# A change to a kernel

A Trainium2 kernel in Tile for eight cores. Each change is traced through the code before it is run; then its result is given, and at the end why.

## The inputs

From the reference program:

~~~python
kernel_name = 'mk_adj_ffn_d2_adj_r2_130863'
~~~

The reference program's inputs, by name, type and shape, before any split over the cores:

~~~text
x: bfloat16 [128, 128, 128]
adj: bfloat16 [128, 128, 128]
L0_gnn_W_w: bfloat16 [128, 128]
L0_gnn_W_b: bfloat16 [128]
L0_gnn_a_w: bfloat16 [256]
L0_gnn_a_b: bfloat16 [1]
L0_ffn_ln_w: bfloat16 [128]
L0_ffn_ln_b: bfloat16 [128]
L0_ffn_W: bfloat16 [128, 128]
L0_ffn_b: bfloat16 [128]
L1_gnn_weight: bfloat16 [256, 128]
L1_gnn_bias: bfloat16 [128]
L1_ffn_Wr: bfloat16 [128, 8]
L1_ffn_br: bfloat16 [8]
L1_ffn_ln_g: bfloat16 [8, 128]
L1_ffn_ln_b: bfloat16 [8, 128]
L1_ffn_W1: bfloat16 [8, 128, 512]
L1_ffn_b1: bfloat16 [8, 512]
L1_ffn_W2: bfloat16 [8, 512, 128]
L1_ffn_b2: bfloat16 [8, 128]
~~~

## The kernel

This version passes the check below.

~~~python
from concourse import mybir
from concourse.masks import make_identity
F32 = mybir.dt.float32
F16 = mybir.dt.float16
BF = mybir.dt.bfloat16
A = mybir.AluOpType
F = mybir.ActivationFunctionType
ET = mybir.EngineType
X_AX = mybir.AxisListType.X
NG = 16
SIZE = (3, 3, 3, 4, 3)
NGRP = len(SIZE)
OFF = [sum(SIZE[:g]) for g in range(NGRP)]
TOK = [n * 128 for n in SIZE]
SETS = ((0, 1), (2, 3), (4,))
SET_OF = {g: i for i, s in enumerate(SETS) for g in s}
CH = {g: sum(SIZE[h] for h in SETS[SET_OF[g]] if h < g) for g in range(NGRP)}
PCS = [sum(SIZE[g] for g in s) for s in SETS]
PC = max(PCS)
TM = max(TOK)
N_IT = 30
EPS = 1e-5
PRIO = (
    {"mm": -342, "tanh": 140, "acc": -72, "silu": 575, "s1": -214, "sq": -429, "msq": -119, "s2": 170, "v": -384, "pow": -277, "tr": 139, "sn": 453, "bias": 281},
    {"mm": 107, "tanh": -78, "acc": 215, "silu": -170, "s1": 147, "sq": 326, "msq": 253, "s2": 134, "v": -365, "pow": -446, "tr": 250, "sn": 93, "bias": 194},
    {"mm": 30, "tanh": 453, "acc": -423, "silu": 320, "s1": 301, "sq": 293, "msq": 350, "s2": 77, "v": -336, "pow": 481, "tr": 38, "sn": -100, "bias": 753},
    {"mm": 23, "tanh": 179, "acc": 22, "silu": 43, "s1": -70, "sq": 333, "msq": 67, "s2": -173, "v": 307, "pow": -61, "tr": -105, "sn": -147, "bias": 305},
    {"mm": 32, "tanh": 365, "acc": -31, "silu": 171, "s1": 75, "sq": -28, "msq": 410, "s2": 173, "v": 204, "pow": 340, "tr": 48, "sn": 342, "bias": 105},
)
BIAS = ("PE", "PE", "DVE", "PE", "PE")
STAGGER = 800
COST = {"mm": ("PE", 0, .513), "tanh": ("ACT", 52, .832), "acc": ("PE", 0, .513), "silu": ("ACT", 52, .832), "s1": ("PE", 0, .1953125),
        "sq": ("DVE", 68, .521), "msq": ("ACT", 54, 0), "s2": ("PE", 0, .1953125), "v": ("DVE", 73, 0), "pow": ("POOL", 346, 1.25),
        "tr": ("PE", 0, .513), "sn": ("DVE", 68, .521), "bias": ("PE", 0, .513)}
DEPS = {"mm": (), "tanh": (("mm", 197),), "acc": (("tanh", 174),), "silu": (("acc", 197),), "s1": (("silu", 190),), "sq": (("silu", 152),),
        "msq": (("s1", 237),), "s2": (("sq", 165),), "v": (("s2", 251), ("msq", 152)), "pow": (("v", 155),), "tr": (("pow", 106),),
        "sn": (("tr", 197),), "bias": (("silu", None),)}
ALLOC = {"s1": "Q1", "s2": "Q2", "tr": "PR"}
FREE = {"msq": "Q1", "v": "Q2", "sn": "PR"}
class Plan:
    LAT = {"PE": 220, "ACT": 175, "DVE": 155, "POOL": 115}
    SLOTS = {"PR": 1, "Q1": 1, "Q2": 1}
    GIVE = {"PR": 149, "Q1": 174, "Q2": 165}
    def __init__(self, mm, tr):
        self.mm, self.tr, self.ops = mm, tr, []
    def op(self, eng, dur, fn, deps, rel=0, alloc=None, free=None, urgent=False, lazy=False, pr=0):
        deps = [d if isinstance(d, tuple) else (d, 0 if d["eng"] == eng == "PE" else self.LAT[d["eng"]]) for d in deps]
        o = {"lazy": lazy, "eng": eng, "dur": dur, "fn": fn, "deps": deps, "rel": rel, "alloc": alloc, "free": free, "urgent": urgent,
             "pr": pr, "tail": 0, "id": len(self.ops), "next": [], "wait": len(deps)}
        self.ops.append(o)
        for d, lat in deps:
            d["next"].append((o, lat))
        return o
    def run(self):
        for o in reversed(self.ops):
            o["tail"] += o["dur"] + (1e6 if o["urgent"] else 0)
            for d, lat in o["deps"]:
                d["tail"] = max(d["tail"], o["tail"] + lat)
        free_at = {e: 0 for e in self.LAT}
        slots = {k: [0] * n for k, n in self.SLOTS.items()}
        ready, out = [o for o in self.ops if not o["wait"]], []
        while ready:
            cand = []
            for o in ready:
                t = max(free_at[o["eng"]], o["rel"])
                if o["alloc"] is not None:
                    if not slots[o["alloc"]]:
                        continue
                    t = max(t, min(slots[o["alloc"]]))
                cand.append((t + o["pr"], -o["tail"], o["id"], t, o))
            _, _, _, t, o = min(c for c in cand if not c[4]["lazy"] or not any(
                d[4]["eng"] == c[4]["eng"] and not d[4]["lazy"] and d[3] < c[3] + c[4]["dur"] for d in cand))
            ready.remove(o)
            o["start"], o["end"] = t, t + o["dur"]
            free_at[o["eng"]] = o["end"]
            if o["alloc"] is not None:
                slots[o["alloc"]].remove(min(slots[o["alloc"]]))
            if o["free"] is not None:
                slots[o["free"]].append(o["end"] + self.GIVE[o["free"]])
            out.append((t, o["fn"]))
            for n, lat in o["next"]:
                n["rel"] = max(n["rel"], o["end"] + lat)
                n["wait"] -= 1
                if not n["wait"]:
                    ready.append(n)
        assert len(out) == len(self.ops)
        return out
def input_shard_spec():
    return {
        "x": (("core_a", "core_b", "hbm"), None, None),
        "adj": (("core_a", "core_b", "hbm"), None, None),
    }
def kernel(tc, ins, outs):
    nc = tc.nc
    out = outs[0]
    with (
        tc.sbuf_pool(name="const", bufs=1) as cp,
        tc.sbuf_pool(name="big", bufs=1) as bp,
        tc.sbuf_pool(name="work", bufs=7) as wp,
        tc.sbuf_pool(name="small", bufs=8) as sp,
        tc.psum_pool(name="pr", bufs=1) as pr,
    ):
        py_cm = tc.psum_pool(name="py", bufs=1)
        py = py_cm.__enter__()
        pq_cm = tc.psum_pool(name="pq", bufs=1)
        pq = pq_cm.__enter__()
        everything = {ET.PE, ET.Activation, ET.DVE, ET.Pool}
        id32 = cp.tile([128, 128], F32, name="id32")
        make_identity(nc, id32[:])
        xb = bp.tile([128, NG, 128], BF, name="xb")
        ab = bp.tile([128, NG, 128], BF, name="ab")
        def load(eng, name, shape, ap):
            t = cp.tile(shape, BF, name="l_" + name)
            eng.dma_start(out=t[:], in_=ap)
            return t
        for g in range(4):
            gs = slice(g * 4, (g + 1) * 4)
            nc.sync.dma_start(out=xb[:, gs, :], in_=ins["x"][gs, :, :].rearrange("g n d -> n g d"))
            nc.sync.dma_start(out=ab[:, gs, :], in_=ins["adj"][gs, :, :].rearrange("g n d -> n g d"))
        q = nc.scalar
        ww = load(q, "ww", [128, 128], ins["L0_gnn_W_w"][:, :])
        a2 = load(q, "a2", [128, 1], ins["L0_gnn_a_w"][128:256].rearrange("(p o) -> p o", o=1))
        wb = load(q, "wb", [128, 1], ins["L0_gnn_W_b"][:].rearrange("(p o) -> p o", o=1))
        q = nc.sync
        fw = load(q, "fw", [128, 128], ins["L0_ffn_W"][:, :])
        flw = load(q, "flw", [128, 128], ins["L0_ffn_ln_w"][:].partition_broadcast(128))
        flb = load(q, "flb", [128, 128], ins["L0_ffn_ln_b"][:].partition_broadcast(128))
        fb = load(q, "fb", [128, 1], ins["L0_ffn_b"][:].rearrange("(p o) -> p o", o=1))
        q = nc.sync
        lng = load(q, "lng", [128, 8], ins["L1_ffn_ln_g"][:, :].rearrange("e d -> d e"))
        lnb = load(q, "lnb", [128, 8], ins["L1_ffn_ln_b"][:, :].rearrange("e d -> d e"))
        w1 = load(q, "w1", [128, 8, 512], ins["L1_ffn_W1"][:, :, :].rearrange("e d h -> d e h"))
        gw = load(q, "gw", [128, 2, 128], ins["L1_gnn_weight"][:, :].rearrange("(k d) f -> d k f", k=2))
        wr = load(q, "wr", [128, 8], ins["L1_ffn_Wr"][:, :])
        br_bc = load(q, "br", [128, 8], ins["L1_ffn_br"][:].partition_broadcast(128))
        b1 = load(q, "b1", [128, 8 * 512], ins["L1_ffn_b1"][:, :].flatten().partition_broadcast(128))
        w2 = load(q, "w2", [128, 8, 4, 128], ins["L1_ffn_W2"][:, :, :].rearrange("e (c h) d -> h e c d", c=4))
        gbrow = cp.tile([128, 128], BF, name="gbrow")
        nc.gpsimd.memset(gbrow[:], 0.0)
        q.dma_start(out=gbrow[0:1, :], in_=ins["L1_gnn_bias"][:].rearrange("(o p) -> o p", o=1))
        b2sel = cp.tile([PC * 8, PC, 128], BF, name="b2sel")
        nc.gpsimd.memset(b2sel[:], 0.0)
        for c in range(PC):
            q.dma_start(out=b2sel[8 * c:8 * c + 8, c, :], in_=ins["L1_ffn_b2"][:, :])
        idb = cp.tile([128, 128], BF, name="idb")
        nc.vector.tensor_copy(idb[:], id32[:])
        idh = cp.tile([128, 128], F16, name="idh")
        nc.vector.tensor_copy(idh[:], id32[:])
        id001 = cp.tile([128, 128], F16, name="id001")
        nc.vector.tensor_scalar(id001[:], id32[:], 0.01, None, A.mult)
        cmh = cp.tile([128, 128], F16, name="cmh")
        nc.vector.tensor_scalar(cmh[:], id32[:], -1.0 / 128, None, A.add)
        def const(name, shape, dt, val):
            t = cp.tile(shape, dt, name=name)
            nc.gpsimd.memset(t[:], val)
            return t
        meanh = const("meanh", [128, 1], F16, 1.0 / 128)
        meanb = const("meanb", [128, 1], BF, 1.0 / 128)
        mhalf = const("mhalf", [128, PC], F32, -0.5)
        onesh = const("onesh", [128, TM], F16, 1.0)
        Y = [py.tile([128, 512], F32, name="Y%d" % g) for g in range(NGRP)]
        def centre_free(src, name):
            m = cp.tile([128, 1], F32, name=name + "m")
            nc.vector.tensor_reduce(m[:], src, X_AX, A.add)
            nc.vector.tensor_scalar(m[:], m[:], -1.0 / 128, None, A.mult)
            o = cp.tile([128, 128], F32, name=name)
            nc.vector.tensor_scalar(o[:], src, m[:, 0:1], None, A.add)
            return o
        gat_w = cp.tile([128, 129], F16, name="gat_w")
        wbf = cp.tile([128, 1], F32, name="wbf")
        tmp = {}
        def prep_gat0():
            tmp["wc"] = centre_free(ww[:], "wc")
            tmp["a2"] = cp.tile([128, 1], F32, name="a2f")
            nc.vector.tensor_copy(tmp["a2"][:], a2[:])
            nc.vector.tensor_copy(wbf[:], wb[:])
        def prep_gat1():
            nc.tensor.matmul(Y[4][:, 0:128], tmp["wc"][:], id32[:], start=True, stop=True)
            nc.tensor.matmul(Y[4][:, 128:129], tmp["wc"][:], tmp["a2"][:], start=True, stop=True)
        def prep_gat2():
            nc.vector.tensor_copy(gat_w[:], Y[4][:, 0:129])
        ffn_w = cp.tile([128, 128], F16, name="ffn_w")
        fbrow = cp.tile([128, 128], F16, name="fbrow")
        nc.gpsimd.memset(fbrow[:], 0.0)
        def prep_ffn0():
            tmp["wl"] = cp.tile([128, 128], F32, name="wl")
            nc.gpsimd.tensor_tensor(tmp["wl"][:], fw[:], flw[:], A.mult)
            tmp["wlb"] = cp.tile([128, 128], F32, name="wlb")
            nc.gpsimd.tensor_tensor(tmp["wlb"][:], fw[:], flb[:], A.mult)
        def prep_ffn1():
            tmp["wlc"] = centre_free(tmp["wl"][:], "wlc")
            b = tmp["b"] = cp.tile([128, 1], F32, name="fbias")
            nc.vector.tensor_reduce(b[:], tmp["wlb"][:], X_AX, A.add)
            nc.vector.tensor_tensor(b[:], b[:], fb[:], A.add)
        def prep_ffn2():
            p = tmp["p"] = pr.tile([128, 512], F32, name="PR")
            nc.tensor.matmul(p[:, 0:128], tmp["wlc"][:], id32[:], start=True, stop=True)
            nc.tensor.matmul(p[0:1, 128:256], tmp["b"][:], id32[:], start=True, stop=True)
        def prep_ffn3():
            nc.scalar.copy(ffn_w[:], tmp["p"][:, 0:128])
            nc.scalar.copy(fbrow[0:1, :], tmp["p"][0:1, 128:256])
        gnn_w = cp.tile([128, 256], F16, name="gnn_w")
        wrh = cp.tile([128, 8], F16, name="wrh")
        def prep_gnn0():
            p = tmp["p"] = pr.tile([128, 512], F32, name="PR")
            nc.tensor.matmul(p[:, 0:256], cmh[:], gw[:].rearrange("p k f -> p (k f)"), start=True, stop=True)
            nc.tensor.matmul(p[:, 256:264], cmh[:], wr[:], start=True, stop=True)
        def prep_gnn1():
            nc.scalar.copy(gnn_w[:], tmp["p"][:, 0:256])
            nc.scalar.copy(wrh[:], tmp["p"][:, 256:264])
        w1h = cp.tile([128, 8, 512], F16, name="w1h")
        lsub = cp.tile([128, 8], F32, name="lsub")
        lngf = cp.tile([128, 8], F32, name="lngf")
        me = cp.tile([128, 8, 128], F16, name="me")
        def prep_me(e):
            if e == 0:
                nc.gpsimd.tensor_copy(lngf[:], lng[:])
                nc.gpsimd.tensor_tensor(lsub[:], lnb[:], lng[:], A.subtract)
                nc.gpsimd.tensor_scalar(lsub[:], lsub[:], 1.0 / 128, None, A.mult)
            nc.gpsimd.tensor_scalar(me[:, e, :], id32[:], lngf[:, e:e + 1], lsub[:, e:e + 1], A.mult, A.add)
        def prep_expert0(e, p):
            tmp[e] = p
            nc.tensor.matmul(p, me[:, e, :], w1[:, e, :], start=True, stop=True)
        def prep_expert1(e):
            nc.vector.scalar_tensor_tensor(w1h[:, e, :], b1[:, e * 512:(e + 1) * 512], 1.0 / 128, tmp[e], op0=A.mult, op1=A.add)
        def evac(which, dst, src):
            if which % 2 == 0:
                nc.scalar.copy(dst, src)
            else:
                nc.vector.tensor_copy(dst, src)
        def pow_half(v, dtype):
            n = v.shape[1]
            r = sp.tile([128, n], dtype, name="rs%d" % n + str(dtype))
            nc.gpsimd.tensor_tensor(r[:], v, mhalf[:, 0:n], A.pow)
            return r
        def chunk(ap, c):
            return ap[:, c * 128:(c + 1) * 128]
        def comb(ap, j):
            return ap.rearrange("p (i j) -> p j i", i=128)[:, j, :]
        def bcast(r16):
            n = r16.shape[1]
            rb = pr.tile([128, 512], F16, name="PR")
            for c in range(n):
                nc.tensor.transpose(chunk(rb[:], c), r16[:, c:c + 1].to_broadcast([128, 128]), idh[:])
            return rb[:, 0:n * 128]
        def work(g, name, dt):
            return wp.tile([128, TM], dt, name=name)[:, 0:TOK[g]]
        def scale(g, sT, rb):
            sn = work(g, "sn", F16)
            nc.vector.tensor_tensor(sn, sT, rb, A.mult)
            return sn
        def per_chunk(ap, w):
            return ap.rearrange("p (c o) -> p c o", o=1).to_broadcast([128, ap.shape[1], w])
        def dur(eng, g, f=1.0):
            return {"ACT": 54 + .832 * TOK[g], "DVE": 70 + .521 * TOK[g] * f, "POOL": 346 + 160 * SIZE[g]}[eng]
        def var_ops(plan, g, st, src, dep, logits=None, comb_too=False, sq_act=False):
            gpg = SIZE[g]
            n = 2 * gpg if comb_too else gpg
            picks = [(c, chunk) for c in range(gpg)] + ([(c, comb) for c in range(gpg)] if comb_too else [])
            def sq():
                st["sq"] = work(g, "sq", BF)
                if sq_act:
                    nc.scalar.activation(st["sq"], src, F.Square)
                else:
                    nc.vector.tensor_tensor(st["sq"], src, src, A.mult)
            def s1():
                q = st["q1"] = pq.tile([128, 128], F32, name="Q1")
                for k, (c, pick) in enumerate(picks):
                    nc.tensor.matmul(q[:, k:k + 1], pick(src, c), meanh[:], start=True, stop=True)
                if logits is not None:
                    logits[0](q)
            def msq():
                m = st["msq"] = sp.tile([128, n], F32, name="msq%d" % n)
                nc.scalar.activation(m[:], st["q1"][:, 0:n], F.Square)
                if logits is not None:
                    logits[1](st["q1"])
            def s2():
                q = st["q2"] = pq.tile([128, 128], F32, name="Q2")
                for k, (c, pick) in enumerate(picks):
                    nc.tensor.matmul(q[:, k:k + 1], pick(st["sq"], c), meanb[:], start=True, stop=True)
            def d():
                st["d"] = sp.tile([128, n], F32, name="d%d" % n)
                nc.vector.tensor_tensor(st["d"][:], st["q2"][:, 0:n], st["msq"][:], A.subtract)
            more = 30 * gpg if logits is not None else 0
            o_sq = plan.op("ACT" if sq_act else "DVE", dur("ACT" if sq_act else "DVE", g), sq, dep)
            o_s1 = plan.op("PE", 28 * n + more, s1, dep, alloc="Q1")
            o_m = plan.op("ACT", 60 + more // 2, msq, [o_s1], free="Q1")
            o_s2 = plan.op("PE", 28 * n, s2, [o_sq], alloc="Q2")
            return plan.op("DVE", 75, d, [o_s2, o_m], free="Q2")
        def clamp(g, st, key, eps):
            v = st["v" + key] = sp.tile([128, SIZE[g]], F32, name="v%s%d" % (key, SIZE[g]))
            nc.vector.tensor_scalar(v[:], st["d"][:, 0:SIZE[g]], 0.0, eps, A.max, A.add)
        XT = bp.tile([128, NG * 128], F16, name="XT")
        xT = bp.tile([128, NG * 128], F16, name="xT")
        adjT = bp.tile([128, NG, 128], BF, name="adjT")
        sn_of = {}
        def gsl(ap, g):
            return ap[:, OFF[g] * 128:OFF[g] * 128 + TOK[g]]
        def norm_ops(plan, g, dep, sq_act=False):
            st = {}
            def pw():
                st["r"] = pow_half(st["vn"][:], F16)
            def tr():
                st["rb"] = bcast(st["r"])
            def sn():
                sn_of[g] = scale(g, gsl(XT, g), st["rb"])
            o = var_ops(plan, g, st, gsl(XT, g), dep, sq_act=sq_act)
            o = plan.op("DVE", 73, lambda: clamp(g, st, "n", EPS), [o])
            o = plan.op("POOL", dur("POOL", g), pw, [o])
            o = plan.op("PE", SIZE[g] * plan.tr, tr, [o], alloc="PR")
            return plan.op("DVE", dur("DVE", g), sn, [o], free="PR")
        def gat(plan, g, t_x, t_adj, o_w):
            st = {}
            gpg, T, f0 = SIZE[g], TOK[g], OFF[g]
            Yg = Y[g][:, 0:T]
            Yc = Yg.rearrange("p (c d) -> p c d", c=gpg)
            def trx():
                for c in range(gpg):
                    nc.tensor.matmul(chunk(Yg, c), xb[:, f0 + c, :], idb[:], start=True, stop=True)
            def evx():
                nc.scalar.copy(gsl(xT, g), Yg)
            def tra():
                st["pa"] = pr.tile([128, 512], BF, name="PR")
                for c in range(gpg):
                    nc.tensor.transpose(chunk(st["pa"][:], c), ab[:, f0 + c, :], idb[:])
            def eva():
                nc.scalar.copy(adjT[:, f0:f0 + gpg, :].rearrange("p g i -> p (g i)"), st["pa"][:, 0:T])
            def ql(q):
                for c in range(gpg):
                    nc.tensor.matmul(q[:, 16 + c:17 + c], chunk(gsl(xT, g), c), gat_w[:, 128:129], start=True, stop=True)
            def qe(q):
                st["ql"] = sp.tile([128, gpg], F32, name="ql%d" % gpg)
                nc.scalar.copy(st["ql"][:], q[:, 16:16 + gpg])
            def pw():
                st["r"] = pow_half(st["vg"][:], F32)
            def hmm():
                for c in range(gpg):
                    nc.tensor.matmul(chunk(Yg, c), chunk(gsl(xT, g), c), gat_w[:, 0:128], start=True, stop=True)
            def f():
                st["f"] = sp.tile([128, gpg], F32, name="f%d" % gpg)
                nc.vector.tensor_tensor(st["f"][:], st["ql"][:], st["r"][:], A.mult)
            def E():
                st["E"] = sp.tile([128, gpg], BF, name="Eb%d" % gpg)
                nc.scalar.activation(st["E"][:], st["f"][:], F.Exp)
            def rE():
                st["rE"] = sp.tile([128, gpg], F32, name="rE%d" % gpg)
                nc.vector.tensor_tensor(st["rE"][:], st["E"][:], st["r"][:], A.mult)
            def hE():
                st["hE"] = work(g, "hE", BF).rearrange("p (c d) -> p c d", c=gpg)
                nc.vector.tensor_tensor(st["hE"], Yc, per_chunk(st["rE"][:], 128), A.mult)
            def den():
                q = st["q3"] = pq.tile([128, 128], F32, name="Q2")
                for c in range(gpg):
                    nc.tensor.matmul(q[:, c:c + 1], adjT[:, f0 + c, :], st["E"][:, c:c + 1], start=True, stop=True)
            def rd():
                st["rd"] = sp.tile([128, gpg], F32, name="rd%d" % gpg)
                nc.vector.reciprocal(st["rd"][:], st["q3"][:, 0:gpg])
            def num():
                for c in range(gpg):
                    nc.tensor.matmul(chunk(Yg, c), adjT[:, f0 + c, :], st["hE"][:, c, :], start=True, stop=True)
            def go():
                st["o"] = work(g, "go", F16).rearrange("p (c d) -> p c d", c=gpg)
                nc.vector.tensor_tensor(st["o"], Yc, per_chunk(st["rd"][:], 128), A.mult)
            def back():
                for c in range(gpg):
                    nc.tensor.matmul(chunk(Yg, c), xb[:, f0 + c, :], idb[:], start=True, stop=False)
                    nc.tensor.matmul(chunk(Yg, c), st["o"][:, c, :], idh[:], start=False, stop=True)
            def xt():
                nc.scalar.activation(gsl(XT, g), Yg, F.Identity, bias=wbf[:, 0:1])
            o_x = plan.op("PE", gpg * plan.tr, trx, [], rel=t_x)
            o_x = plan.op("ACT", dur("ACT", g), evx, [o_x])
            o_a = plan.op("PE", gpg * plan.tr, tra, [], rel=t_adj, alloc="PR")
            o_a = plan.op("ACT", dur("ACT", g), eva, [o_a], free="PR")
            o = var_ops(plan, g, st, gsl(xT, g), [o_x, o_w], (ql, qe))
            o = plan.op("DVE", 73, lambda: clamp(g, st, "g", EPS), [o])
            o_r = plan.op("POOL", dur("POOL", g), pw, [o])
            o_h = plan.op("PE", gpg * plan.tr, hmm, [o_x, o_w])
            o = plan.op("DVE", 73, f, [o_r])
            o_E = plan.op("ACT", 97, E, [o])
            o = plan.op("DVE", 73, rE, [o_E])
            o = plan.op("DVE", dur("DVE", g, 2), hE, [o, o_h])
            o_d = plan.op("PE", 140, den, [o_E, o_a], alloc="Q2")
            o_d = plan.op("DVE", 90, rd, [o_d], free="Q2")
            o = plan.op("PE", gpg * plan.tr, num, [o, o_a])
            o = plan.op("DVE", dur("DVE", g, 2), go, [o, o_d])
            o = plan.op("PE", 2 * gpg * plan.tr, back, [o])
            o = plan.op("ACT", dur("ACT", g) + 94, xt, [o])
            return norm_ops(plan, g, [o]), o_E
        st_of = {}
        def Yt(g):
            return Y[g][:, 0:TOK[g]]
        def f_bias(g, it):
            if BIAS[g] == "PE":
                nc.tensor.matmul(Yt(g), fbrow[:], onesh[:, 0:TOK[g]], start=True, stop=False)
            else:
                nc.vector.tensor_copy(Yt(g), tmp["b"][:, 0:1].to_broadcast([128, TOK[g]]))
        def f_mm(g, it):
            nc.tensor.matmul(Yt(g), cmh[:] if it == 0 else ffn_w[:], sn_of[g], start=(it == 0), stop=True,
                             skip_group_check=(it > 0 and BIAS[g] != "PE"))
        def f_tanh(g, it):
            st = st_of[g] = {}
            st["t"] = work(g, "t", F16)
            nc.scalar.activation(st["t"], Yt(g), F.Tanh)
        def f_acc(g, it):
            nc.tensor.matmul(Yt(g), id001[:], st_of[g]["t"], start=False, stop=True, skip_group_check=True)
        def f_silu(g, it):
            s = st_of[g]["s"] = work(g, "s", F16)
            nc.scalar.activation(s, Yt(g), F.Silu)
        def f_s1(g, it):
            q = st_of[g]["q1"] = pq.tile([128, 128], F32, name="Q1")
            for c in range(SIZE[g]):
                nc.tensor.matmul(q[:, c:c + 1], chunk(st_of[g]["s"], c), meanh[:], start=True, stop=True)
        def f_msq(g, it):
            m = st_of[g]["msq"] = sp.tile([128, SIZE[g]], F32, name="msq%d" % SIZE[g])
            nc.scalar.activation(m[:], st_of[g]["q1"][:, 0:SIZE[g]], F.Square)
        def f_sq(g, it):
            s = st_of[g]["s"]
            q = st_of[g]["sq"] = work(g, "sq", BF)
            nc.vector.tensor_tensor(q, s, s, A.mult)
        def f_s2(g, it):
            q = st_of[g]["q2"] = pq.tile([128, 128], F32, name="Q2")
            for c in range(SIZE[g]):
                nc.tensor.matmul(q[:, c:c + 1], chunk(st_of[g]["sq"], c), meanb[:], start=True, stop=True)
        def f_v(g, it):
            st = st_of[g]
            v = st["v"] = sp.tile([128, SIZE[g]], F32, name="v%d" % SIZE[g])
            nc.vector.scalar_tensor_tensor(v[:], st["q2"][:, 0:SIZE[g]], EPS, st["msq"][:], op0=A.add, op1=A.subtract)
        def f_pow(g, it):
            st_of[g]["r"] = pow_half(st_of[g]["v"][:], F16)
        def f_tr(g, it):
            st_of[g]["rb"] = bcast(st_of[g]["r"])
        def f_sn(g, it):
            sn_of[g] = scale(g, st_of[g]["s"], st_of[g]["rb"])
        STAGE = {"bias": f_bias, "mm": f_mm, "tanh": f_tanh, "acc": f_acc, "silu": f_silu, "s1": f_s1, "msq": f_msq,
                 "sq": f_sq, "s2": f_s2, "v": f_v, "pow": f_pow, "tr": f_tr, "sn": f_sn}
        xc_of = {}
        gate_of = {}
        gT_of = {}
        X = bp.tile([128, NG, 128], F32, name="X")
        qs_of = [bp.tile([128, n, 8], F32, name="qs%d" % p) for p, n in enumerate(PCS)]
        v1_of = [bp.tile([128, n], F32, name="v1%d" % p) for p, n in enumerate(PCS)]
        r1_of = [bp.tile([128, n], F32, name="r1%d" % p) for p, n in enumerate(PCS)]
        def mid(plan, g, o_sn, o_w):
            st = {}
            gpg, T, f0, p = SIZE[g], TOK[g], OFF[g], SET_OF[g]
            part = slice(CH[g], CH[g] + gpg)
            Yg = Yt(g)
            def mm():
                nc.tensor.matmul(Yg, ffn_w[:], sn_of[g], start=True, stop=True)
            def ev():
                nc.vector.scalar_tensor_tensor(gsl(XT, g), Yg, tmp["b"][:, 0:1], gsl(XT, g), op0=A.add, op1=A.add)
            def p2():
                for c in range(gpg):
                    nc.tensor.matmul(chunk(Yg, c), chunk(sn_of[g], c), gnn_w[:, 128:256], start=True, stop=True)
            def p2e():
                st["p2"] = work(g, "p2s", BF)
                nc.scalar.copy(st["p2"], Yg)
            def omm():
                nc.tensor.matmul(Yg, gbrow[:], onesh[:, 0:T], start=True, stop=False)
                nc.tensor.matmul(Yg, gnn_w[:, 0:128], sn_of[g], start=False, stop=False)
                for c in range(gpg):
                    nc.tensor.matmul(chunk(Yg, c), chunk(st["p2"], c), adjT[:, f0 + c, :], start=False, stop=(c == gpg - 1))
            def res():
                nc.vector.scalar_tensor_tensor(gsl(XT, g), Yg, 0.0, gsl(XT, g), op0=A.max, op1=A.add)
            def log_mm(q):
                for c in range(gpg):
                    nc.tensor.matmul(q[:, 16 + 8 * c:24 + 8 * c], comb(gsl(XT, g), c), wrh[:], start=True, stop=True)
            def log_ev(q):
                nc.scalar.copy(qs_of[p][:, part, :], q[:, 16:16 + gpg * 8].rearrange("p (c e) -> p c e", e=8))
            def v1():
                nc.vector.tensor_scalar(v1_of[p][:, part], st["d"][:, gpg:2 * gpg], 0.0, EPS, A.max, A.add)
            def pw():
                st["r12"] = pow_half(st["v12"][:], F16)
            def tr():
                st["rb"] = bcast(st["r12"])
            def sn():
                st["sn"] = scale(g, gsl(XT, g), st["rb"])
            def pc():
                nc.tensor.matmul(Yg.rearrange("p (j i) -> p j i", j=gpg), cmh[:], st["sn"].rearrange("p (i j) -> p j i", j=gpg), start=True, stop=True)
            def xcs():
                xc = xc_of[g] = bp.tile([128, T], F16, name="xc%d" % g)
                nc.scalar.activation(xc[:], Yg, F.Copy, bias=1.0, scale=(1.0 + EPS) ** -0.5)
            w = T / 512
            o_x = plan.op("PE", w * plan.mm, mm, [o_sn])
            o_x = plan.op("DVE", dur("DVE", g, 2), ev, [o_x])
            o_n = norm_ops(plan, g, [o_x], sq_act=True)
            o = plan.op("PE", w * plan.mm, p2, [o_n, o_w])
            o = plan.op("ACT", dur("ACT", g), p2e, [o])
            o = plan.op("PE", 3 * w * plan.mm, omm, [o])
            o_x = plan.op("DVE", dur("DVE", g, 2), res, [o])
            d = var_ops(plan, g, st, gsl(XT, g), [o_x], (log_mm, log_ev), True, sq_act=True)
            o = plan.op("DVE", 73, lambda: clamp(g, st, "12", EPS * EPS / (1.0 + EPS)), [d])
            q = plan.op("DVE", 73, v1, [d])
            o = o_pw = plan.op("POOL", dur("POOL", g), pw, [o])
            o = plan.op("PE", w * plan.mm, tr, [o], alloc="PR")
            o = plan.op("DVE", dur("DVE", g), sn, [o], free="PR")
            o = plan.op("PE", w * plan.mm, pc, [o])
            return plan.op("ACT", dur("ACT", g), xcs, [o]), q, o_pw
        def gate(plan, p, dep):
            st = {}
            PC = PCS[p]
            bc = lambda ap: per_chunk(ap, 8)
            new = lambda k, w=8: st.setdefault(k, sp.tile([128, PC, w] if w > 1 else [128, PC], F32, name="g%d_" % PC + k))
            tt = nc.vector.tensor_tensor
            def tr(pool):
                st["pt"] = pool.tile([128, 1024], BF, name="PR")[0:PC * 8, 0:128]
                nc.tensor.transpose(st["pt"], st["gb"][:], idb[:])
            def tre():
                gT = gT_of[p] = bp.tile([PC * 8, 128], BF, name="gT%d" % p)
                nc.vector.tensor_copy(gT[:], st["pt"])
            def fin():
                gt = gate_of[p] = bp.tile([128, PC, 8], F32, name="gate%d" % p)
                tt(gt[:], st["e1"][:], st["e2"][:], A.add)
            def cast():
                st["gb"] = sp.tile([128, PC * 8], BF, name="gb%d" % PC)
                nc.gpsimd.tensor_copy(st["gb"][:], gate_of[p][:].rearrange("p c e -> p (c e)"))
            brx = br_bc[:].rearrange("p (o e) -> p o e", o=1).to_broadcast([128, PC, 8])
            o = dep
            for eng, dur, fn in (
                ("POOL", 346 + 160 * PC, lambda: nc.gpsimd.tensor_tensor(r1_of[p][:], v1_of[p][:], mhalf[:, 0:PC], A.pow)),
                ("DVE", 135, lambda: tt(new("l")[:], qs_of[p][:], bc(r1_of[p][:]), A.mult)),
                ("DVE", 135, lambda: tt(st["l"][:], st["l"][:], brx, A.add)),
                ("DVE", 135, lambda: nc.vector.tensor_reduce(new("m1", 1)[:], st["l"][:], X_AX, A.max)),
                ("DVE", 135, lambda: tt(new("e1")[:], st["l"][:], bc(st["m1"][:]), A.is_ge)),
                ("DVE", 135, lambda: nc.vector.scalar_tensor_tensor(new("l2")[:], st["e1"][:], -1e30, st["l"][:], op0=A.mult, op1=A.add)),
                ("DVE", 135, lambda: nc.vector.tensor_reduce(new("m2", 1)[:], st["l2"][:], X_AX, A.max)),
                ("DVE", 75, lambda: tt(new("dd", 1)[:], st["m2"][:], st["m1"][:], A.subtract)),
                ("DVE", 135, lambda: tt(new("e2")[:], st["l2"][:], bc(st["m2"][:]), A.is_ge)),
                ("ACT", 97, lambda: nc.scalar.activation(new("th", 1)[:], st["dd"][:], F.Tanh, scale=0.5)),
                ("DVE", 75, lambda: nc.vector.tensor_scalar(new("wa", 1)[:], st["th"][:], -0.5, 0.5, A.mult, A.add)),
                ("DVE", 75, lambda: nc.vector.tensor_scalar(new("wb", 1)[:], st["th"][:], 0.5, 0.5, A.mult, A.add)),
                ("DVE", 135, lambda: tt(st["e1"][:], st["e1"][:], bc(st["wa"][:]), A.mult)),
                ("DVE", 135, lambda: tt(st["e2"][:], st["e2"][:], bc(st["wb"][:]), A.mult)),
                ("DVE", 135, fin),
                ("POOL", 176, cast),
            ):
                o = [plan.op(eng, dur, fn, o, pr=600 * p)]
            def both(pool):
                tr(pool)
                tre()
            return both
        def residual(g, j0, n, pool):
            p = SET_OF[g]
            pb = pool.tile([128, 512], F32, name="PR")[:, 0:n * 128].rearrange("p (j d) -> p j d", j=n)
            for j in range(n):
                nc.tensor.matmul(pb[:, j, :], comb(gsl(XT, g), j0 + j), idh[:], start=True, stop=False)
                nc.tensor.matmul(pb[:, j, :], gT_of[p][:], b2sel[0:8 * PCS[p], CH[g] + j0 + j, :], start=False, stop=True)
            xs = X[:, OFF[g] + j0:OFF[g] + j0 + n, :]
            nc.vector.tensor_tensor(xs, pb, xs, A.add)
        def warm_table(func):
            w = sp.tile([128, 1], F32, name="warm")
            nc.scalar.activation(w[:], mhalf[:, 0:1], func)
        head = Plan(427, 107)
        o_w = head.op("DVE", 800, prep_gat0, [], rel=2800)
        o_w = head.op("PE", 860, prep_gat1, [o_w])
        o_w = head.op("DVE", 200, prep_gat2, [o_w])
        arrive = ((3700, 4600), (5400, 6700), (7500, 8300), (9000, 9800), (9000, 9800))
        ends = [gat(head, g, arrive[g][0], arrive[g][1], o_w) for g in range(NGRP)]
        o = head.op("POOL", 800, prep_ffn0, [], rel=9500)
        o = head.op("DVE", 700, prep_ffn1, [o])
        o = head.op("PE", 1080, prep_ffn2, [o], alloc="PR")
        head.op("ACT", 320, prep_ffn3, [o], free="PR")
        head.op("ACT", 1400, lambda: warm_table(F.Silu), [e for _, e in ends])
        for e in range(8):
            head.op("POOL", 421 if e else 871, lambda e=e: prep_me(e), [], rel=13000, lazy=True)
        events = head.run()
        loop, prev, started = Plan(0, 0), {}, []
        for it in range(N_IT):
            for g in range(NGRP):
                for name, (eng, fix, per) in COST.items():
                    T = TOK[g]
                    deps = [(prev[d, g], lat) for d, lat in DEPS[name] if lat is not None]
                    if name == "bias":
                        deps = [(prev["silu", g], 174 if BIAS[g] == "PE" else 152)]
                        if BIAS[g] == "DVE":
                            eng, fix, per = "DVE", 68, 1.043
                    if name == "mm" and it:
                        deps += [(prev["sn", g], 149), (prev["bias", g], 0 if BIAS[g] == "PE" else 149)]
                    prev[name, g] = loop.op(eng, fix + per * T, None, deps, rel=g * STAGGER if name == "mm" else 0,
                                            alloc=ALLOC.get(name), free=FREE.get(name), pr=PRIO[g][name])
                    started.append((it, g, name, prev[name, g]))
        loop.run()
        base = max(o["end"] + 125 - g * STAGGER for g, (o, _) in enumerate(ends))
        last = {}
        late = Plan(300, 75)
        for it, g, name, o in started:
            if name == "bias" and it == N_IT - 1:
                continue
            fn = lambda name=name, g=g, it=it: STAGE[name](g, it)
            t = base + o["start"]
            if it < N_IT - 1:
                events.append((t, fn))
            else:
                last[name, g] = late.op(o["eng"], o["dur"], fn, [(last[d, g], lat) for d, lat in DEPS[name]], rel=t, alloc=ALLOC.get(name), free=FREE.get(name), urgent=True)
        end_silu = [last["silu", g] for g in range(NGRP)]
        o_w = late.op("PE", 270, prep_gnn0, [], rel=end_silu[0]["rel"], alloc="PR")
        o_w = late.op("ACT", 320, prep_gnn1, [o_w], free="PR")
        late.op("ACT", 1400, lambda: warm_table(F.Gelu), end_silu)
        ends = [mid(late, g, last["sn", g], o_w) for g in range(NGRP)]
        gate_tr = [gate(late, p, [o for g in s for o in ends[g][1:]]) for p, s in enumerate(SETS)]
        for e in range(2):
            o = late.op("PE", 300, lambda e=e: prep_expert0(e, pr.tile([128, 512], F32, name="PR")[:]), end_silu, alloc="PR", lazy=True)
            late.op("DVE", 602, lambda e=e: prep_expert1(e), [o], free="PR", lazy=True)
        events += late.run()
        with tc.manual_schedule(engines=everything):
            for _, fn in sorted(events, key=lambda z: z[0]):
                fn()
        pq_cm.__exit__(None, None, None)
        py_cm.__exit__(None, None, None)
        ph_cm = tc.psum_pool(name="ph", bufs=3, reuse_waits="tile")
        ph = ph_cm.__enter__()
        p2_cm = tc.psum_pool(name="pr2", bufs=1, reuse_waits="tile")
        pr2 = p2_cm.__enter__()
        turn = [0]
        def slot():
            turn[0] ^= 1
            return (pr, pr2)[turn[0]]
        hs_of = {}
        pieces = [(g, 0, SIZE[g]) for g in range(NGRP - 1)] + [(NGRP - 1, 0, SIZE[-1] - 1), (NGRP - 1, SIZE[-1] - 1, 1)]
        every = [bp.tile([128, 8, n * 128], BF, name="every%d" % i) for i, (_, _, n) in enumerate(pieces)]
        flat = out[:, :, :].rearrange("(r a) n d -> r (a n d)", r=8)
        def outv(g, j0, n):
            rows = flat[:, OFF[g] * 16384:(OFF[g] + SIZE[g]) * 16384].rearrange("r (p f) -> p r f", p=128)
            return rows[:, :, j0 * 128:(j0 + n) * 128]
        def up(i, e):
            g, j0, n = pieces[i]
            T = n * 128
            hs_of[(i, e)] = []
            for k in range(2):
                hp = ph.tile([128, 2, 512], F32, name="hp")
                for j in range(2):
                    hc = 2 * k + j
                    nc.tensor.matmul(hp[:, j, 0:T], w1h[:, e, hc * 128:(hc + 1) * 128], xc_of[g][:, j0 * 128:j0 * 128 + T], start=True, stop=True)
                h = wp.tile([128, 2, 512], F16, name="h")
                nc.scalar.activation(h[:, :, 0:T], hp[:, :, 0:T], F.Gelu)
                hs_of[(i, e)].append(h)
        def down(i, e):
            g, j0, n = pieces[i]
            p = SET_OF[g]
            hs = hs_of.pop((i, e))
            if e == 5 and j0 == 0 and g == SETS[p][0]:
                gate_tr[p](slot())
            if e == 6:
                residual(g, j0, n, slot())
            yp = slot().tile([128, 512], F32, name="PR")
            for j in range(n):
                for hc in range(4):
                    nc.tensor.matmul(chunk(yp[:], j), chunk(hs[hc // 2][:, hc % 2, :], j), w2[:, e, hc, :], start=(hc == 0), stop=(hc == 3))
            dst = X
            if e == 7:
                dst = bp.tile([128, n, 128], BF, name="mine%d" % i)
            for j in range(n):
                k = OFF[g] + j0 + j
                gc = gate_of[p][:, CH[g] + j0 + j, e:e + 1]
                if e == 0:
                    nc.vector.tensor_scalar(X[:, k, :], chunk(yp[:], j), gc, None, A.mult)
                    continue
                nc.vector.scalar_tensor_tensor(dst[:, j if e == 7 else k, :], chunk(yp[:], j), gc, X[:, k, :], op0=A.mult, op1=A.add)
            return dst
        def send(i, mine):
            with tc.collective(replica_groups=[list(range(8))], shared_outs=[every[i][:]], sems=1) as cc:
                (recv,) = cc.sems
                cc.remote_dma_broadcast_einops(every[i][:], mine[:].rearrange("p j d -> p (j d)"), remote_sem=recv, repeat="R p f -> S p R f")
                cc.wait_inc(recv, 16, acquire=[every[i][:]])
            nc.sync.dma_start(out=outv(*pieces[i]), in_=every[i][:])
        units = [(i, e) for i in range(len(pieces)) for e in range(8)]
        with tc.manual_schedule(engines={ET.PE, ET.Activation, ET.DVE}):
            up(*units[0])
            for i, u in enumerate(units):
                if i + 1 < len(units):
                    up(*units[i + 1])
                if i in (0, 2, 4):
                    hp = ph.tile([128, 2, 512], F32, name="hp")
                    for k in range(2):
                        prep_expert0(i + 2 + k, hp[:, k, :])
                    for k in range(2):
                        prep_expert1(i + 2 + k)
                dst = down(*u)
                if u[1] == 7:
                    send(u[0], dst)
        p2_cm.__exit__(None, None, None)
        ph_cm.__exit__(None, None, None)
~~~

## The check

Each version is built for the chip and then run in the instruction-level simulator with its race detector on. The run must end, and the outputs must be finite and agree with the reference within bounds. A version can fail by a data race, a semaphore race, a deadlock, NaN or inf, wrong values, a read of memory that it has not written, or a refusal by the build. The simulator fills memory that was never written with NaN and refuses most reads of bytes that still belong to an earlier tile. Tile gives a tile its slot at its first write; tiles of one tag take their slots in the order in which the code first writes them, while other ready work may be reordered; a deadlock over slots is found when the kernel is built. The race detector takes semaphore waits and drains, with what follows from them, as order. Queue order serves between TensorE's matmuls and transposes, except in the row-tile case below; on another engine it does not order a compute instruction's write after an earlier compute instruction's read, whatever the distance. It also counts as data races, when nothing orders them, two engines on one PSUM bank and 32-partition quadrant, reads included; two matmuls from different row tiles of one tiling mode into one bank and quadrant; and two Pool instructions in which different Q7 cores both read or both write the same 16 partitions, the cores being counted from each operand's start partition. A wait on an engine's compute instruction covers its earlier compute instructions. Most reads of SBUF or PSUM bytes last written under another tensor's name are refused, padding included.

## Change 1, to the kernel above

~~~diff
--- before.py
+++ after.py
@@ -37,6 +37,15 @@
         "sn": (("tr", 197),), "bias": (("silu", None),)}
 ALLOC = {"s1": "Q1", "s2": "Q2", "tr": "PR"}
 FREE = {"msq": "Q1", "v": "Q2", "sn": "PR"}
+HEAD_PR = (
+    15, 1120, 462, 207, 820, 588, -290, 1275, 739, 179, -213, 746, 763, 14, 633, 171, 747, 775, 506, -263, 581, 371, 694, 738, 1663,
+    -252, 560, 532, 622, 317, 572, 359, 695, 235, 301, 631, 317, 1461, 812, 395, 49, -340, 554, 274, -231, 826, 414, 860, 1044, 901,
+    260, 629, 562, 457, 715, 166, 1143, 641, 1007, 861, 536, 212, -12, 1181, -178, 102, 964, 227, 859, -256, 430, 951, 375, 190, 250,
+    -138, 810, 851, 1157, 267, 439, 434, 475, 638, 604, 960, 1160, 59, 363, 165, 493, 252, 241, -150, 747, 898, 446, 1102, 558, 1459,
+    -46, 404, 979, 145, 733, 745, 1050, 670, 849, 850, -170, 412, 715, 433, 995, 346, 758, 1160, 600, -190, 905, 1176, 1197, 938, 828,
+    790, 957, 483, 1267, 974, 70, 558, -244, 600, 105, -75, 979, 864, 142, 495, 1292, 163, 656, 742, 262, 822, 3, 812, 162, 874, 900,
+    330, 1092, -63, 87, -204, 894, 686, 576, 950, 391, 1165, 1605, 25, 852, 347, 1260, 196, 139, -25, 549,
+)
 class Plan:
     LAT = {"PE": 220, "ACT": 175, "DVE": 155, "POOL": 115}
     SLOTS = {"PR": 1, "Q1": 1, "Q2": 1}
@@ -51,7 +60,9 @@
         for d, lat in deps:
             d["next"].append((o, lat))
         return o
-    def run(self):
+    def run(self, prs=None):
+        for o, pr in zip(self.ops, prs or ()):
+            o["pr"], o["lazy"] = pr, False
         for o in reversed(self.ops):
             o["tail"] += o["dur"] + (1e6 if o["urgent"] else 0)
             for d, lat in o["deps"]:
@@ -67,7 +78,7 @@
                     if not slots[o["alloc"]]:
                         continue
                     t = max(t, min(slots[o["alloc"]]))
-                cand.append((t + o["pr"], -o["tail"], o["id"], t, o))
+                cand.append((t + o["pr"], 0 if prs else -o["tail"], o["id"], t, o))
             _, _, _, t, o = min(c for c in cand if not c[4]["lazy"] or not any(
                 d[4]["eng"] == c[4]["eng"] and not d[4]["lazy"] and d[3] < c[3] + c[4]["dur"] for d in cand))
             ready.remove(o)
@@ -308,7 +319,8 @@
             o = plan.op("DVE", 73, lambda: clamp(g, st, "n", EPS), [o])
             o = plan.op("POOL", dur("POOL", g), pw, [o])
             o = plan.op("PE", SIZE[g] * plan.tr, tr, [o], alloc="PR")
-            return plan.op("DVE", dur("DVE", g), sn, [o], free="PR")
+            o = plan.op("DVE", dur("DVE", g), sn, [o], free="PR")
+            return o
         def gat(plan, g, t_x, t_adj, o_w):
             st = {}
             gpg, T, f0 = SIZE[g], TOK[g], OFF[g]
@@ -367,7 +379,7 @@
                     nc.tensor.matmul(chunk(Yg, c), st["o"][:, c, :], idh[:], start=False, stop=True)
             def xt():
                 nc.scalar.activation(gsl(XT, g), Yg, F.Identity, bias=wbf[:, 0:1])
-            o_x = plan.op("PE", gpg * plan.tr, trx, [], rel=t_x)
+            o_x = plan.op("PE", gpg * plan.tr, trx, [o_w] if g == NGRP - 1 else [], rel=t_x)
             o_x = plan.op("ACT", dur("ACT", g), evx, [o_x])
             o_a = plan.op("PE", gpg * plan.tr, tra, [], rel=t_adj, alloc="PR")
             o_a = plan.op("ACT", dur("ACT", g), eva, [o_a], free="PR")
@@ -561,9 +573,10 @@
         o = head.op("PE", 1080, prep_ffn2, [o], alloc="PR")
         head.op("ACT", 320, prep_ffn3, [o], free="PR")
         head.op("ACT", 1400, lambda: warm_table(F.Silu), [e for _, e in ends])
+        o_me = []
         for e in range(8):
-            head.op("POOL", 421 if e else 871, lambda e=e: prep_me(e), [], rel=13000, lazy=True)
-        events = head.run()
+            o_me = [head.op("POOL", 421 if e else 871, lambda e=e: prep_me(e), o_me, rel=15000, lazy=True)]
+        events = head.run(HEAD_PR)
         loop, prev, started = Plan(0, 0), {}, []
         for it in range(N_IT):
             for g in range(NGRP):
@@ -580,6 +593,7 @@
                                             alloc=ALLOC.get(name), free=FREE.get(name), pr=PRIO[g][name])
                     started.append((it, g, name, prev[name, g]))
         loop.run()
+        print("ENDS", [o["end"] for o,_ in ends], flush=True)
         base = max(o["end"] + 125 - g * STAGGER for g, (o, _) in enumerate(ends))
         last = {}
         late = Plan(300, 75)
~~~

### Trace

1. Hunks in order.
   - `HEAD_PR`: a new tuple of priorities, plain Python.
   - `run(self, prs=None)`: overwrites `o["pr"]` and clears `lazy`.
   - Candidate key: the tail is replaced by 0 when `prs` is given.
   - `norm_ops`: returns `o` instead of the call.
   - `gat`: `trx` of group 4 gains the dependence `[o_w]`; it touches Y4's bank.
   - `prep_me`: the eight operations become a chain, rel 15000, not lazy; they touch `me`, `lsub`, `lngf` on Pool.
   - `head.run(HEAD_PR)`: a new order for all head work on tags PR, Q1, Q2.
   - `print("ENDS"...)`: host only.
   No device instruction is added. Only emission order and the time `base` change.

2. Does the tuple match the operations? Head has 3 `prep_gat` operations. Each `gat` makes 4 (trx, evx, tra, eva), 5 from `var_ops`, 13 from clamp to xt, and 9 in `norm_ops`: 31, times 5 is 155. Then 4 `prep_ffn`, 1 warm, 8 `prep_me`: 171. The rows hold 25, 25, 25, 25, 25, 26, 20: also 171. `zip` would tolerate a mismatch anyway.

3. Can the key comparison break? The tuple is `(t + pr, 0, id, t, o)`. The ids differ, so the dict is never compared. With `lazy` False everywhere the filter keeps all candidates, so `min` is never empty unless all ready work lacks a slot.

4. Can slots starve the planner? PR is taken by `tra`, `tr` and `prep_ffn2`, and given back by `eva`, `sn` and `prep_ffn3`, each needing only its taker. Q1 goes from `s1` to `msq`, again direct. Q2 goes from `s2` to `d`, and `d` also needs `msq`, hence Q1, which always drains. `den` to `rd` is direct. There is no cycle whatever the priorities, and the assertion on `len(out)` holds.

5. Does emission order still respect dependences? An operation becomes ready only at `n["wait"] == 0`, and its `rel` is at least each producer's `end + lat`. Durations are positive, so `sorted(events, ...)` emits producers first. Within one plan, keys such as `st["q1"]`, `tmp["b"]` and `sn_of[g]` therefore exist at use. Per-engine starts never go back, because `t = max(free_at, rel)`.

6. Hidden hazards on Y banks. `prep_gat1` writes `Y[4][:, 0:129]` and `prep_gat2` reads it. `trx` of group 4 overwrites columns 0:384 of the same bank. With priorities 1120 and 462 on the prep operations, could `trx` slip between them? The new `[o_w]` points at `prep_gat2`, which closes that. Within a group the chain trx, evx, hmm, hE, num, go, back, xt is explicit: `num` depends on hE, `back` on go, and `hmm` on evx since `o_x` was reassigned.

7. Head and loop plans do not know each other's slots. Could a loop `s1` on Q1 be emitted while a head Q1 tile still awaits its reader, making a queue cycle? `base` is the maximum over g of `end + 125 - g*800`, so group 4's head `sn` ends by base + 3075. Working back from it: sn 270, PE latency 220, tr 321, 115, pow 826, 155 and clamp 73 put head `d` before about base + 1000. The first loop `s1` of group 0 comes after mm 197, 197, tanh 371, 174, acc 197, 197, silu 371, 190, near base + 1900. Q1 and Q2 are drained. The first loop `tr` follows sq, s2, v and pow at about base + 3800, after every head `sn`. These bounds come from `base`, not from the chosen priorities, so the reordering cannot undo them.

8. `prep_ffn` is not tied to `base`. Could priorities 576, 950, 391, 1165 push `ffn_w`, `fbrow` or `tmp["b"]` past their use? Rel is 9500 and durations 800, 700, 1080, 320 with latencies sum to about 3500. If other ready operations do not hold them up for long, about 13000 to 15000 is plausible. For group 4, starting at 9000, the chain trx, evx, s1, msq, d, clamp, pow, f, E, rE, hE, num, go, back, xt and the norm adds about 10100 even unobstructed, so base is at least about 16000. The first user, the bias of iteration 0, comes near base + 1900, and `ffn_w` only at iteration 1. The margin is several microseconds.

9. `prep_me`: eight operations from 15000, 871 + 7·421 plus 115 each, end near 19600 or later, so they interleave with loop `pow` on Pool. They take no PSUM slot. The chain puts `lsub` and `lngf` before e = 1..7. `prep_expert0` reads `me` only after the last silu, 29 iterations later. All Pool operands start at partition 0, so the same Q7 core serves each partition; Tile supplies the waits for the in-place `lsub` update, needed because the Trainium skill says same-engine order is no completion guarantee between cores.

10. SBUF pool rotation. `sq` has 7 slots; each group has at most one live `sq`, so at most 5 live. `sn`: five from head, loop ones from base + 4000, while `mm` of group 4 is read at base + 3200. Small tags such as `msq3` have 8 slots and 8 head tiles; the ninth is a loop tile after all of them were read. No tile shape changed, so no space sum is needed.

11. `warm_table` with 1605 is emitted late, perhaps inside loop ACT work. It writes only `warm` and depends on the five `E` operations. Its position alters table loads, hence time, not values.

12. Weighing: no fault was found. The riskiest spot is group 4's `trx` on Y4 under the reshuffled order, closed by `[o_w] if g == NGRP - 1`. Next is the head-to-loop overlap of Q1, Q2 and PR, closed by the `base` line. The arithmetic is unchanged, so values should agree. The forecast is a pass; the remaining doubt is a slot rotation in an order not simulated by hand.

Verdict before the run: it passes the check (chance of passing: 90 in 100).

### Result

The version passed the check.

## Why change 1 passed

A near version read memory that it had not written, or went out of bounds:

~~~text
concourse.bass_interp.WorkerFailure: Worker process crashed during simulation: 1 (exit code 1), 2 (exit code 1), 3 (exit code 1), 4 (exit code 1), 5 (exit code 1), 6 (exit code 1), 7 (exit code 1), 8 (exit code 1)
Worker 1 raised RuntimeError: Attempt to read data for sbuf tensor lngf_202 (id: 42) accessed memory that's uninitialized
(The other workers' errors are in this exception's `raised`, and on stderr.)
~~~

From that version to this one (the hunks that bear on the fault; one other is left out):

~~~diff
--- before.py
+++ after.py
@@ -39,11 +39,11 @@
 FREE = {"msq": "Q1", "v": "Q2", "sn": "PR"}
 HEAD_PR = (
-    559, 64, 155, -157, -314, 197, 583, -23, 84, 907, -294, 590, 14, -206, 677, 621, 949, 759, 649, -126, 619, 652, 351, 918, 842, 588,
-    528, 643, 95, 1263, 167, 327, 583, 522, -191, 742, 749, 957, 384, -201, 708, 590, 780, -364, -111, 379, 674, 826, -238, 856, 659,
-    544, 870, -88, 782, -64, 724, 1177, 531, 439, 1002, 670, -125, 530, 775, 872, 759, 92, 977, 652, 70, 1110, -406, 150, -334, 1004,
-    202, 499, 871, 4, 1027, -61, 907, 948, 1263, 965, 403, 708, 356, 706, -94, 646, 169, 564, 238, 1135, 408, 799, 538, 50, 315, 298,
-    -169, 615, -101, 29, 436, 502, 578, -7, 854, 981, 434, 1162, 493, 387, 1077, 900, 716, 523, -143, 33, 358, 41, 8, 405, 315, 580,
-    482, 789, 606, 732, 1012, 90, 354, 874, 1099, -17, 1412, 1244, 77, 781, 880, -26, 682, 743, 712, 291, 427, 1037, 853, 415, 69, 731,
-    -55, -266, 998, -135, 658, 756, 966, 735, 2067, 322, 691, 70, -119, 492, 1414, 587, 478,
+    15, 1120, 462, 207, 820, 588, -290, 1275, 739, 179, -213, 746, 763, 14, 633, 171, 747, 775, 506, -263, 581, 371, 694, 738, 1663,
+    -252, 560, 532, 622, 317, 572, 359, 695, 235, 301, 631, 317, 1461, 812, 395, 49, -340, 554, 274, -231, 826, 414, 860, 1044, 901,
+    260, 629, 562, 457, 715, 166, 1143, 641, 1007, 861, 536, 212, -12, 1181, -178, 102, 964, 227, 859, -256, 430, 951, 375, 190, 250,
+    -138, 810, 851, 1157, 267, 439, 434, 475, 638, 604, 960, 1160, 59, 363, 165, 493, 252, 241, -150, 747, 898, 446, 1102, 558, 1459,
+    -46, 404, 979, 145, 733, 745, 1050, 670, 849, 850, -170, 412, 715, 433, 995, 346, 758, 1160, 600, -190, 905, 1176, 1197, 938, 828,
+    790, 957, 483, 1267, 974, 70, 558, -244, 600, 105, -75, 979, 864, 142, 495, 1292, 163, 656, 742, 262, 822, 3, 812, 162, 874, 900,
+    330, 1092, -63, 87, -204, 894, 686, 576, 950, 391, 1165, 1605, 25, 852, 347, 1260, 196, 139, -25, 549,
 )
 class Plan:
@@ -574,6 +574,7 @@
         head.op("ACT", 320, prep_ffn3, [o], free="PR")
         head.op("ACT", 1400, lambda: warm_table(F.Silu), [e for _, e in ends])
+        o_me = []
         for e in range(8):
-            head.op("POOL", 421 if e else 871, lambda e=e: prep_me(e), [], rel=13000, lazy=True)
+            o_me = [head.op("POOL", 421 if e else 871, lambda e=e: prep_me(e), o_me, rel=15000, lazy=True)]
         events = head.run(HEAD_PR)
         loop, prev, started = Plan(0, 0), {}, []
~~~

The weakest place is `prep_me`. Only `e == 0` writes `lngf` and `lsub`; every `e` reads both in `nc.gpsimd.tensor_scalar(me[:, e, :], ...)`. The planner orders only the edges it is given.

In the near version the eight operations had `[]` as dependences and `rel=13000`, and `o["pr"], o["lazy"] = pr, False` gave each its own priority. The last eight numbers are 322, 691, 70, -119, 492, 1414, 587, 478. All eight share the same `t` on Pool, so `e=3` (-119) and `e=2` (70) are emitted before `e=0` (322). `lngf` is then read before any write, as the message says of `lngf_202`.

In this version `o_me = [head.op(..., o_me, rel=15000, lazy=True)]` chains the eight. The edge is needed: the new numbers are 25, 852, 347, 1260, 196, 139, -25, 549, and without it `e=6` (-25) would precede `e=0` (25) (not run).

The kernel before change 1 had no edge either. Equal priority and the longer tail of `e=0` (871 against 421) ranked it first wherever the `lazy` filter let it through. The rule comes from the code; the message confirms it.

On a chip. No chip run of this version is shown, and a pass in the simulator leaves that open.

The trace in hindsight. The forecast was right. Step 9 decided it: "The chain puts `lsub` and `lngf` before e = 1..7" is the edge that the near version lacked. The trace did not work out that the priorities alone would put `e=6` first, and step 12 named group 4's `trx` as riskiest instead; the near version's message names `lngf`, not that bank. Recounted and holding: 171 operations and 171 priorities, `d` by about base + 940, loop `s1` near base + 1894, loop `tr` near base + 3775, group 4's chain about 10124, the `prep_me` chain ending near 19623. One reason in step 9 does not fit: the skill's warning is about partitions that a different Q7 core wrote, while here, as the step itself says, the same core serves each partition, so it is not why the in-place `lsub` update needs a wait. Step 8's "13000 to 15000" and step 10's slot rotation were estimates; the pass shows only that neither did harm in this schedule.

To carry over. When a planner's priorities are replaced or its tie-breaking removed, check that each operation that fills a shared buffer on its first call has an explicit edge to every later reader, since a former order by tail or id may no longer decide.
